# Rebalanced one-hot work between the Scalar and Vector engines, new order for the graph phase on three engines, and warm-up matmuls

A Trainium2 kernel in raw Bass, reviewed for correctness before it was run.

## The reference

~~~python
import numpy as np
import jax
import jax.numpy as jnp
def _softmax(x, axis=-1):
    return jax.nn.softmax(x, axis=axis)
def _gelu(x):
    return jax.nn.gelu(x, approximate=True)
def _silu(x):
    return jax.nn.silu(x)
def _sigmoid(x):
    return jax.nn.sigmoid(x)
def _layernorm(x, axis=-1, eps=1e-05):
    m = jnp.mean(x, axis=axis, keepdims=True)
    v = jnp.var(x, axis=axis, keepdims=True)
    return (x - m) / jnp.sqrt(v + eps)
def _scatter_add(tgt, idx, src, axis=0):
    return tgt.at[idx].add(src)
def _segment_sum(src, seg, n):
    return jax.ops.segment_sum(src, seg, n)
kernel_name = 'mk_gnn_ffn_d1_gnn_r32_2cafde'
def setup_inputs(seed: int=0):
    np.random.seed(seed)
    _w = jnp.asarray
    def _rec_inputs():
        import jax
        import jax.numpy as jnp
        _gk = jax.random.key(seed)
        x = -6.415e-05 + 1 * jax.random.normal(jax.random.fold_in(_gk, 1), (625, 512), jnp.float32)
        src = jax.random.randint(jax.random.fold_in(_gk, 2), (10000,), 0, 625, jnp.int32)
        dst = jnp.minimum((625 * jax.random.uniform(jax.random.fold_in(_gk, 3), (10000,)) ** 2.0).astype(jnp.int32), 19999)
        _o = jnp.argsort(dst, stable=True)
        src = src[_o]
        dst = dst[_o]
        return (x, src, dst)
    x, src, dst = _rec_inputs()
    def _L0_gnn_setup():
        import jax, jax.numpy as jnp
        import numpy as np
        N = 625
        E_RAND = 4375
        D_IN = 512
        D_OUT = 512
        SLOPE = 0.2
        key = jax.random.key(seed)
        k1, k2, k3, k4 = jax.random.split(key, 4)
        nodes = jax.random.normal(k1, (N, D_IN), dtype=jnp.float32)
        ei = jax.random.randint(k2, (2, E_RAND), 0, N, dtype=jnp.int64)
        loops = jnp.arange(N, dtype=jnp.int64)
        edge_index = jnp.concatenate([ei, jnp.stack([loops, loops])], axis=1)
        W = jax.random.normal(k3, (D_IN, D_OUT), dtype=jnp.float32) * (1.0 / np.sqrt(D_IN))
        b_w = jnp.zeros((D_OUT,), dtype=jnp.float32)
        a = jax.random.normal(k4, (2 * D_OUT,), dtype=jnp.float32) * (1.0 / np.sqrt(2 * D_OUT))
        b_a = jnp.zeros((), dtype=jnp.float32)
        return {'nodes': nodes, 'edge_index': edge_index, 'W': W, 'b_w': b_w, 'a': a, 'b_a': b_a}
    _L0_gnn_all = _L0_gnn_setup()
    _L0_gnn_in = {k: v for k, v in _L0_gnn_all.items() if k in ('W', 'b_w', 'a', 'b_a')}
    del _L0_gnn_all
    def _L0_ffn_setup():
        import jax, jax.numpy as jnp
        import numpy as np
        DIM, DEPTH, MULT = (512, 3, 4)
        E = 2 ** DEPTH
        HID = MULT * DIM
        B, S = (4, 1024)
        def _leaf_probs(flat_x, rw, rb):
            n_tok = flat_x.shape[0]
            leaf = jnp.ones((n_tok, 1), dtype=flat_x.dtype)
            for d in range(DEPTH):
                off, n = (2 ** d - 1, 2 ** d)
                logits = flat_x @ rw[off:off + n].T + rb[off:off + n]
                p = jax.nn.sigmoid(logits)
                leaf = (leaf[:, :, None] * jnp.stack([1.0 - p, p], axis=2)).reshape(n_tok, 2 * n)
            return leaf
        key = jax.random.key(seed)
        ks = jax.random.split(key, 7)
        sd = 1.0 / np.sqrt(DIM)
        sh = 1.0 / np.sqrt(HID)
        return {'x': jax.random.normal(ks[0], (B, S, DIM), dtype=jnp.float32), 'rw': jax.random.normal(ks[1], (E - 1, DIM), dtype=jnp.float32) * sd, 'rb': jax.random.normal(ks[2], (E - 1,), dtype=jnp.float32) * sd, 'w1': jax.random.normal(ks[3], (E, DIM, HID), dtype=jnp.float32) * sd, 'b1': jax.random.normal(ks[4], (E, HID), dtype=jnp.float32) * sd, 'w2': jax.random.normal(ks[5], (E, HID, DIM), dtype=jnp.float32) * sh, 'b2': jax.random.normal(ks[6], (E, DIM), dtype=jnp.float32) * sh}
    _L0_ffn_all = _L0_ffn_setup()
    _L0_ffn_in = {k: v for k, v in _L0_ffn_all.items() if k in ('rw', 'rb', 'w1', 'b1', 'w2', 'b2')}
    del _L0_ffn_all
    return {'x': x, 'src': src, 'dst': dst, 'L0_gnn_W': _L0_gnn_in['W'], 'L0_gnn_b_w': _L0_gnn_in['b_w'], 'L0_gnn_a': _L0_gnn_in['a'], 'L0_gnn_b_a': _L0_gnn_in['b_a'], 'L0_ffn_rw': _L0_ffn_in['rw'], 'L0_ffn_rb': _L0_ffn_in['rb'], 'L0_ffn_w1': _L0_ffn_in['w1'], 'L0_ffn_b1': _L0_ffn_in['b1'], 'L0_ffn_w2': _L0_ffn_in['w2'], 'L0_ffn_b2': _L0_ffn_in['b2']}
def reference(x, src, dst, L0_gnn_W, L0_gnn_b_w, L0_gnn_a, L0_gnn_b_a, L0_ffn_rw, L0_ffn_rb, L0_ffn_w1, L0_ffn_b1, L0_ffn_w2, L0_ffn_b2):
    import jax
    import jax.numpy as jnp
    def _L0_gnn_ref(nodes, edge_index, W, b_w, a, b_a):
        import jax, jax.numpy as jnp
        import numpy as np
        N = 625
        E_RAND = 4375
        D_IN = 512
        D_OUT = 512
        SLOPE = 0.2
        h = nodes @ W + b_w
        src = edge_index[0]
        dst = edge_index[1]
        s_dst = h @ a[:D_OUT]
        s_src = h @ a[D_OUT:]
        e = jax.nn.leaky_relu(s_dst[dst] + s_src[src] + b_a, negative_slope=SLOPE)
        w = jnp.exp(e)
        denom = jax.ops.segment_sum(w, dst, num_segments=N)
        alpha = w / denom[dst]
        out = jax.ops.segment_sum(alpha[:, None] * h[src], dst, num_segments=N)
        return out
    def _L0_ffn_ref(x, rw, rb, w1, b1, w2, b2):
        import jax, jax.numpy as jnp
        import numpy as np
        DIM, DEPTH, MULT = (512, 3, 4)
        E = 2 ** DEPTH
        HID = MULT * DIM
        B, S = (4, 1024)
        def _leaf_probs(flat_x, rw, rb):
            n_tok = flat_x.shape[0]
            leaf = jnp.ones((n_tok, 1), dtype=flat_x.dtype)
            for d in range(DEPTH):
                off, n = (2 ** d - 1, 2 ** d)
                logits = flat_x @ rw[off:off + n].T + rb[off:off + n]
                p = jax.nn.sigmoid(logits)
                leaf = (leaf[:, :, None] * jnp.stack([1.0 - p, p], axis=2)).reshape(n_tok, 2 * n)
            return leaf
        b, s, dim = x.shape
        flat_x = x.reshape(b * s, dim)
        leaf_probs = _leaf_probs(flat_x, rw, rb)
        h = jnp.einsum('nd,edh->neh', flat_x, w1) + b1[None]
        h = jax.nn.gelu(h, approximate=False)
        y = jnp.einsum('neh,ehd->ned', h, w2) + b2[None]
        out = jnp.einsum('ned,ne->nd', y, leaf_probs)
        return out.reshape(b, s, dim)
    edge_index = jnp.stack([src, dst])
    x = x + _L0_gnn_ref(_layernorm(x, axis=-1), edge_index, L0_gnn_W, L0_gnn_b_w, L0_gnn_a, L0_gnn_b_a)
    x = x + _L0_ffn_ref(_layernorm(x, axis=-1)[None], L0_ffn_rw, L0_ffn_rb, L0_ffn_w1, L0_ffn_b1, L0_ffn_w2, L0_ffn_b2)[0]
    return x
_drawn_inputs = setup_inputs
def setup_inputs(seed=0):
    import zlib
    import numpy as np
    out = dict(_drawn_inputs(seed))
    spreads = {'L0_gnn_b_w': (0.0, 0.1)}
    factors = {'L0_ffn_rb': 8.0, 'L0_ffn_b1': 4.556, 'L0_ffn_b2': 6.472}
    for name, (base, spread) in spreads.items():
        noise = np.random.default_rng([zlib.crc32(name.encode()), seed]).standard_normal(out[name].shape)
        drawn = base * np.exp(spread * noise) if base else spread * noise
        out[name] = jnp.asarray(drawn.astype(out[name].dtype))
    for name, factor in factors.items():
        out[name] = (out[name] * factor).astype(out[name].dtype)
    return out
~~~

## The kernel before

This version passed the check below.

Parts that the change does not touch are left out, as marked.

~~~python
from contextlib import ExitStack
import concourse.bass as bass
from concourse import mybir
ALU = mybir.AluOpType
ACT = mybir.ActivationFunctionType
F32 = mybir.dt.float32
F32R = mybir.dt.float32r
F16 = mybir.dt.float16
I32 = mybir.dt.int32
P = 128
N = 625
TB = 125
NB = N // TB
D = 512
DK = D // P
E = 8
HID = 2048
HT = HID // P
CW = 512
CH = HID // CW
TC = CW // P
NP = N + 1
HALVES = ((0, 314), (314, 312))
ROUND_DOWN = 0.4375
UNITS = 2 * HT
PIECES = DK + TC
EPS = 1e-5
SLOPE = 0.2
FLT_MAX = 3.4028234663852886e38
EDGES = 10000
EC = EDGES // TB
LO_N = 313
OW = 314
SW = 626
FIELD = 4096.0
FIELD_BITS = 12
STEP = 4
OH_STEPS = 3
GROUPS = (7, 7, 6)
ACT_ROWS = (1, 1, 2, 2) + (1,) * 16
CONSTS = 8
assert sum(GROUPS) * STEP == EC and max(GROUPS) * STEP * TB < FIELD
def gnn_ffn_kernel(nc, x, src, dst, w_gnn, b_w, a_vec, b_a, rw_t, rb, w1, b1_t, w2, b2, out):
    with ExitStack() as ctx:
        def sb(scope, name, shape, dt=F32):
            return scope.enter_context(nc.sbuf_tensor(name, shape, dt))
        def sem(name):
            return ctx.enter_context(nc.semaphore(name))
        y_ps = ctx.enter_context(nc.psum_tensor("y_ps", [P, NB, 512], F32))
        r_ps = ctx.enter_context(nc.psum_tensor("r_ps", [P, 3, 512], F32))
        acc = sb(ctx, "acc", [TB, NB, D])
        xn = sb(ctx, "xn", [TB, NB, D])
        xt_hi = sb(ctx, "xt_hi", [P, DK, NP], F32R)
        xt_lo = sb(ctx, "xt_lo", [P, DK, NP], F32R)
        ident = sb(ctx, "ident", [P, P])
        stats = sb(ctx, "stats", [TB, NB, 6])
        moments = sb(ctx, "moments", [TB, NB, 2])
        var_eps = sb(ctx, "var_eps", [TB, NB])
        minus_half = sb(ctx, "minus_half", [TB, NB])
        rstd = sb(ctx, "rstd", [TB, NB])
        leaf = sb(ctx, "leaf", [TB, NB, E])
        rb_col = sb(ctx, "rb_col", [7, 1])
        rb_neg = sb(ctx, "rb_neg", [7, 1])
        e_neg_t = sb(ctx, "e_neg_t", [7, NP])
        one_plus = sb(ctx, "one_plus", [TB, NB, 7])
        prob = sb(ctx, "prob", [TB, NB, 7, 2])
        pair = sb(ctx, "pair", [TB, NB, 4])
# ... lines 68 to 72 left out
        with ExitStack() as gnn:
            wg_raw = w_raw[0][:, 0:DK, :]
            count = sb(gnn, "count", [TB, NB, 2, OW], I32)
            hg_hi = sb(gnn, "hg_hi", [TB, NB, D], F32R)
            hg_lo = sb(gnn, "hg_lo", [TB, NB, D], F32R)
            h = xn[:, 0:2, :]
            a_bc = xn[:, 2:4, :]
            bw_bc = xn[:, 4, :]
            rwt = sb(gnn, "rwt", [P, DK, P])
            rwt_hi = sb(gnn, "rwt_hi", [P, DK, P], F32R)
            rwt_lo = sb(gnn, "rwt_lo", [P, DK, P], F32R)
            ba_bc = sb(gnn, "ba_bc", [TB, 1])
            s_dst = sb(gnn, "s_dst", [TB, NB])
# ... lines 86 to 88 left out
            s_bc = sb(gnn, "s_bc", [TB, NP])
            ex_lin = sb(gnn, "ex_lin", [TB, NB, NP])
            ex_sl = sb(gnn, "ex_sl", [TB, 2, NP])
            scratch = ex_sl[:, 0, 0:D]
            diag = ex_sl[:, 1, 0:N].rearrange("p (b n) -> p b n", b=NB)
            ones_f = sb(gnn, "ones_f", [TB, TB])
            iota_src = sb(gnn, "iota_src", [TB, SW], F16)
            edge_i = sb(gnn, "edge_i", [TB, 2, EC], I32)
            edge_f = sb(gnn, "edge_f", [TB, 2, EC])
# ... lines 98 to 101 left out
            dst_val_neg = sb(gnn, "dst_val_neg", [TB, EC])
            distance = sb(gnn, "distance", [TB, 2, OW], F16)
            neg_mean = sb(gnn, "neg_mean", [TB, NB])
            shift = sb(gnn, "shift", [TB, NB])
            count_up = sb(gnn, "count_up", [TB, NB, OW], I32)
            count_dn = sb(gnn, "count_dn", [TB, NB, OW], I32)
            den = sb(gnn, "den", [TB, NB])
            den_safe = sb(gnn, "den_safe", [TB, NB])
            rden = sb(gnn, "rden", [TB, NB])
            with ExitStack() as early:
                wg_hi = sb(early, "wg_hi", [P, DK, D], F32R)
                wg_lo = sb(early, "wg_lo", [P, DK, D], F32R)
                oh_src = sb(early, "oh_src", [TB, OH_STEPS * STEP, SW], F16)
                oh_dst = sb(early, "oh_dst", [TB, OH_STEPS * STEP, OW], F16)
            with ExitStack() as late:
                attn_hi = sb(late, "attn_hi", [TB, NB, NP], F32R)
                attn_lo = sb(late, "attn_lo", [TB, NB, NP], F32R)
        w_raw.append(sb(ctx, "w_raw1", [P, PIECES, CW]))
# ... lines 120 to 194 left out
        def _(sp):
            sp.dma_start(edge_i[:, 0, :], src.rearrange("(p c) -> p c", c=EC)).then_inc(edges_in, 16)
            sp.dma_start(edge_i[:, 1, :], dst.rearrange("(p c) -> p c", c=EC)).then_inc(edges_in, 16)
            sp.dma_start(acc[:], x.rearrange("(b p) d -> p b d", p=TB)).then_inc(x_in, 16)
            sp.dma_start(wg_raw, w_gnn.rearrange("(k p) n -> p k n", p=P)).then_inc(wg_in, 16)
            def load_chunk(e, c):
                slot = c % 2
# ... lines 202 to 209 left out
            sp.dma_start(ba_bc[:], b_a.partition_broadcast(TB)).then_inc(vec_in, 16)
            sp.wait_ge(wg_ready, DK)
            load_chunk(0, 0)
            sp.wait_ge(consts_ready, CONSTS)
            sp.dma_start(rwt[:, :, 0:7], rw_t.rearrange("p (k n) -> p k n", k=DK)).then_inc(ffn_vec_in, 16)
            sp.dma_start(rb_col[:], rb.rearrange("(p n) -> p n", n=1)).then_inc(ffn_vec_in, 16)
            sp.dma_start(b1_sb[:], b1_t).then_inc(ffn_vec_in, 16)
# ... lines 217 to 234 left out
        def _(pool):
            pool.iota(iota_src[:], [[1, SW]], base=0, channel_multiplier=0,
                      allow_small_or_imprecise_dtypes=True).then_inc(iota_ready, 1)
            pool.memset(ident[:], 0.0).then_inc(pool_seq, 1)
            pool.wait_ge(pool_seq, 1)
# ... lines 240 to 250 left out
            pool.tensor_tensor(rstd[:], var_eps[:], minus_half[:], ALU.pow).then_inc(rstd_ready, 1)
            for k in range(DK):
                pool.wait_ge(wg_hi_ready, k + 1)
                pool.tensor_tensor(wg_lo[:, k, :], wg_raw[:, k, :], wg_hi[:, k, :].bitcast(F32),
                                   ALU.subtract).then_inc(wg_ready, 1)
            for jb in range(NB):
                pool.wait_ge(count_up_ready, jb + 1)
                pool.tensor_copy(count[:, jb, 1, :], count_up[:, jb, :]).then_inc(up_added, 1)
            def weight_lo(*pieces):
                for m in pieces:
# ... lines 261 to 270 left out
            pool.tensor_tensor(rwt_lo[:], rwt[:], rwt_hi[:].bitcast(F32), ALU.subtract).then_inc(rt_ready, 1)
            for gr in (1, 2):
                for jb in range(NB):
                    pool.wait_ge(up_added, NB * (gr - 1) + jb + 1)
                    pool.wait_ge(count_up_ready, NB * gr + jb + 1)
                    pool.tensor_tensor(count[:, jb, 1, :], count[:, jb, 1, :], count_up[:, jb, :],
                                       ALU.add).then_inc(up_added, 1)
                    pool.wait_ge(counts_read, NB * gr + jb + 1)
                    if gr == 2:
                        pool.wait_ge(dn_added, jb + 1)
                    pool.tensor_tensor(count[:, jb, 0, :], count[:, jb, 0, :], count_dn[:, jb, :],
# ... lines 282 to 290 left out
        @block.scalar
        def _(act):
            def normalize(b):
                act.activation(xn[:, b, :], acc[:, b, :], ACT.Identity, bias=shift[:, b:b + 1],
                               scale=rstd[:, b:b + 1]).then_inc(xn_ready, 1)
            def transposed_hi(*blocks):
                for i in blocks:
                    b = i % NB
                    act.wait_ge(tp_done, i + 1)
                    act.activation(xt_hi[:, :, b * TB:(b + 1) * TB],
                                   r_ps[:, TP_BANK[i], 0:DK * TB].rearrange("p (k n) -> p k n", k=DK),
                                   ACT.Copy).then_inc(xt_hi_ready, 1)
            def far(*steps):
                for i in steps:
                    if i >= OH_STEPS:
                        act.wait_ge(oh_used, i - (OH_STEPS - 1))
                    for r in range(ACT_ROWS[i]):
                        n = sum(ACT_ROWS[:i]) + r
                        c = STEP - ACT_ROWS[i] + r
                        col = slice(STEP * i + c, STEP * i + c + 1)
                        if n >= 2:
                            act.wait_ge(oh_far_ready, n - 1)
                        act.activation(distance[:, n % 2, :], iota_src[:, 0:OW], ACT.Abs,
                                       bias=dst_lo_neg[:, col]).then_inc(distance_ready, 1)
                        act.wait_ge(distance_ready, n + 1)
                        act.activation(oh_dst[:, i % OH_STEPS * STEP + c, :], distance[:, n % 2, :], ACT.Relu,
                                       bias=dst_val[:, col], scale=dst_val_neg[:, col]).then_inc(oh_far_ready, 1)
            def upper_counts(gr):
                for jb in range(NB):
                    if jb < NB - 1:
                        act.wait_ge(cnt_done, (NB - 1) * gr + jb + 1)
                    else:
                        act.wait_ge(oh_used, sum(GROUPS[:gr + 1]))
                    if gr >= 1 and jb == 0:
                        act.wait_ge(counts_read, NB * gr)
                        act.wait_ge(up_added, NB * gr)
                    act.activation(count_up[:, jb, :], y_ps[0:TB, jb, 0:OW], ACT.Copy, scale=1.0 / FIELD,
                                   bias=-ROUND_DOWN).then_inc(count_up_ready, 1)
            def weight_hi(*pieces):
                for m in pieces:
                    act.activation(w_hi[0][:, m, :], w_raw[0][:, m, :], ACT.Copy).then_inc(w_hi_ready, 1)
            def h_hi_part(b):
                act.wait_ge(hg_ready, b + 1)
                act.activation(hg_hi[:, b, :], h[:, b % 2, :], ACT.Copy).then_inc(hg_hi_ready, 1)
            def exponentials(jb):
                act.activation(ex_lin[:, jb, :], s_bc[:], ACT.Exp, bias=s_src_b[:, jb:jb + 1]).then_inc(ex_ready, 1)
                if jb >= 2:
                    act.wait_ge(ex_max, jb - 1)
                act.activation(ex_sl[:, jb % 2, :], s_bc[:], ACT.Exp, bias=s_src_s[:, jb:jb + 1],
                               scale=SLOPE).then_inc(ex_ready, 1)
            act.wait_ge(iota_ready, 1)
            act.wait_ge(keys_ready, 1)
            far(0, 1, 2, 3)
            act.wait_ge(shift_ready, 1)
            for b in range(NB):
                normalize(b)
            far(4, 5)
            transposed_hi(0, 1, 2)
            act.wait_ge(wg_in, 16)
            for k in range(DK):
                act.activation(wg_hi[:, k, :], wg_raw[:, k, :], ACT.Copy).then_inc(wg_hi_ready, 1)
                if k == 1:
                    transposed_hi(3, 4)
            far(6, 7, 8)
            upper_counts(0)
            far(9)
            h_hi_part(0)
            far(10)
            h_hi_part(1)
            act.wait_ge(w_in[0], 32)
            weight_hi(0, 1)
            far(11)
            h_hi_part(2)
            weight_hi(2, 3)
            far(12)
            h_hi_part(3)
            weight_hi(4, 5)
            far(13)
            h_hi_part(4)
            weight_hi(6, 7)
            act.wait_ge(ffn_vec_in, 48)
            act.activation(rwt_hi[:], rwt[:], ACT.Copy).then_inc(rt_hi_ready, 1)
            far(14)
            act.wait_ge(sbc_done, 1)
            act.wait_ge(consts_ready, CONSTS)
            act.activation(s_bc[:, 0:4 * TB], r_ps[0:TB, 1, 0:4 * TB], ACT.Copy).then_inc(sbc_copied, 1)
            act.activation(s_bc[:, 4 * TB:N], r_ps[0:TB, 2, 0:TB], ACT.Copy).then_inc(sbc_copied, 1)
            far(15)
            upper_counts(1)
            far(16)
            act.wait_ge(sbc_copied, 2)
            act.wait_ge(scores_ready, 1)
            exponentials(0)
            far(17)
            exponentials(1)
            far(18)
            exponentials(2)
            far(19)
            exponentials(3)
            exponentials(4)
            upper_counts(2)
            for jb in range(NB):
                act.wait_ge(attn_ready, jb + 1)
                act.activation(attn_hi[:, jb, :], ex_lin[:, jb, :], ACT.Copy).then_inc(attn_hi_ready, 1)
            for b in range(NB - 1):
                act.wait_ge(shift_ready, 2 + b)
                normalize(b)
                if b >= 1:
                    transposed_hi(NB + b - 1)
            transposed_hi(NB + 3, NB + 4)
            act.wait_ge(rb_ready, 1)
            for hf, (n0, nw) in enumerate(HALVES):
                act.wait_ge(router_done, hf + 1)
                w = min(nw, N - n0)
                act.activation(e_neg_t[:, n0:n0 + w], y_ps[0:7, hf, 0:w], ACT.Exp, bias=rb_neg[:],
                               scale=-1.0).then_inc(e_neg_ready, 1)
            def expert(e, last):
                act.wait_ge(b1_ready, e + 1)
                for c in range(CH):
                    for t in range(TC):
                        j = TC * c + t
                        for hf, (n0, nw) in enumerate(HALVES):
                            u = 2 * j + hf
                            act.wait_ge(h_done, e * UNITS + u + 1)
                            if j >= 2:
                                act.wait_ge(h_ready, e * UNITS + u - 3)
                            act.activation(g[:, j % 2, n0:n0 + nw], r_ps[:, u % 3, 0:nw], ACT.Gelu,
                                           bias=b1_now[:, j:j + 1]).then_inc(gelu_done, 1)
                        if last and c == CH - 1:
                            continue
                        for m in (2 * t, 2 * t + 1):
                            s = (c + 1) % 2
                            if m == 0:
                                act.wait_ge(w_in[s], e * (32 * CH // 2) + 32 * ((c + 1) // 2 + 1))
                            if c == CH - 1 and m == PIECES - 1:
                                act.wait_ge(gelu_done, e * UNITS + UNITS)
                            act.activation(w_hi[s][:, m, :], w_raw[s][:, m, :], ACT.Copy).then_inc(w_hi_ready, 1)
                if not last:
                    act.activation(b1_now[:], b1_sb[:, bass.ds(e * HT + HT, HT)], ACT.Copy).then_inc(b1_ready, 1)
            act.activation(b1_now[:], b1_sb[:, 0:HT], ACT.Copy).then_inc(b1_ready, 1)
            with act.Fori(0, E - 1) as e:
                expert(e, False)
            expert(E - 1, True)
        @block.vector
        def _(dve):
# ... lines 436 to 444 left out
            def transposed_lo(i):
                b = i % NB
                dve.wait_ge(xt_hi_ready, i + 1)
                dve.tensor_tensor(xt_lo[:, :, b * TB:(b + 1) * TB],
                                  r_ps[:, TP_BANK[i], 0:DK * TB].rearrange("p (k n) -> p k n", k=DK),
                                  xt_hi[:, :, b * TB:(b + 1) * TB].bitcast(F32), ALU.subtract).then_inc(xt_ready, 1)
            def one_hot_step(i):
                if i >= OH_STEPS:
                    dve.wait_ge(oh_used, i - (OH_STEPS - 1))
                for c in range(STEP):
                    s = i % OH_STEPS * STEP + c
                    col = slice(i * STEP + c, i * STEP + c + 1)
                    one_hot = dve.tensor_scalar(oh_src[:, s, :], iota_src[:], edge_f[:, 0, col], None, ALU.is_equal)
                    if c >= STEP - ACT_ROWS[i]:
                        one_hot.then_inc(oh_ready, 1)
                        continue
                    dve.tensor_scalar(oh_dst[:, s, :], iota_src[:, 0:OW], dst_lo[:, col], dst_val[:, col],
                                      ALU.is_equal, ALU.mult).then_inc(oh_ready, 1)
            def lower_count(gr, jb):
                dve.wait_ge(count_up_ready, NB * gr + jb + 1)
                low = count[:, jb, 0, :] if gr == 0 else count_dn[:, jb, :]
                dve.scalar_tensor_tensor(low, count_up[:, jb, :], -FIELD, y_ps[0:TB, jb, 0:OW],
                                         ALU.mult, ALU.add).then_inc(counts_read, 1)
            def scores(b):
                dve.wait_ge(hg_done, b + 1)
                if b >= 2:
                    dve.wait_ge(hg_lo_ready, b - 1)
                dve.tensor_tensor(h[:, b % 2, :], r_ps[0:TB, (b + 2) % 3, :], bw_bc, ALU.add).then_inc(hg_ready, 1)
                dve.wait_ge(hg_ready, b + 1)
                for s, half in ((s_dst, 0), (s_src, 1)):
                    dve.tensor_tensor_reduce(out=scratch, in0=h[:, b % 2, :], in1=a_bc[:, half, :], scale=1.0,
                                             scalar=0.0, op0=ALU.mult, op1=ALU.add,
                                             accum_out=s[:, b:b + 1]).then_inc(dve_seq, 1)
                    dve.wait_ge(dve_seq, landed())
            def exp_max(jb):
                dve.wait_ge(ex_ready, 2 * jb + 2)
                dve.tensor_tensor(ex_lin[:, jb, :], ex_lin[:, jb, :], ex_sl[:, jb % 2, :], ALU.max).then_inc(ex_max, 1)
            dve.wait_ge(edges_in, 32)
            dve.tensor_copy(edge_f[:], edge_i[:]).then_inc(dve_seq, 1)
            dve.wait_ge(dve_seq, landed())
            dve.tensor_scalar(upper[:], edge_f[:, 1, :], float(LO_N), None, ALU.is_ge).then_inc(dve_seq, 1)
            dve.wait_ge(dve_seq, landed())
            dve.scalar_tensor_tensor(dst_lo[:], upper[:], -float(LO_N), edge_f[:, 1, :], ALU.mult,
                                     ALU.add).then_inc(dve_seq, 1)
            landed()
            dve.tensor_scalar(dst_val[:], upper[:], FIELD - 1.0, 1.0, ALU.mult, ALU.add).then_inc(dve_seq, 1)
            landed()
            dve.wait_ge(dve_seq, seq[0])
            dve.tensor_scalar(dst_lo_neg[:], dst_lo[:], -1.0, None, ALU.mult)
            dve.tensor_scalar(dst_val_neg[:], dst_val[:], -1.0, None, ALU.mult).then_inc(keys_ready, 1)
            dve.wait_ge(iota_ready, 1)
            one_hot_step(0)
            one_hot_step(1)
            dve.wait_ge(x_in, 16)
            for b in range(NB):
                dve.bn_stats(stats[:, b, :], acc[:, b, :]).then_inc(dve_seq, 1)
                landed()
            dve.wait_ge(dve_seq, seq[0])
            for b in range(NB):
                dve.bn_aggr(moments[:, b, :], stats[:, b, :]).then_inc(dve_seq, 1)
                landed()
            dve.wait_ge(dve_seq, seq[0])
            dve.tensor_scalar(var_eps[:], moments[:, :, 1], EPS, None, ALU.add).then_inc(ve_ready, 1)
            one_hot_step(2)
            dve.wait_ge(rstd_ready, 1)
            dve.scalar_tensor_tensor(shift[:], moments[:, :, 0], -1.0, rstd[:], ALU.mult, ALU.mult).then_inc(shift_ready, 1)
            for i in range(3, 6):
                one_hot_step(i)
            for b in range(3):
                transposed_lo(b)
            one_hot_step(6)
            transposed_lo(3)
            transposed_lo(4)
            one_hot_step(7)
            one_hot_step(8)
            for jb in range(NB):
                lower_count(0, jb)
            dve.wait_ge(vec_in, 64)
            for b in range(NB):
                one_hot_step(9 + b)
                scores(b)
            for b in range(NB):
                dve.tensor_scalar(diag[:, b, :], ident[0:TB, 0:TB], s_dst[:, b:b + 1], None,
                                  ALU.mult).then_inc(diag_ready, 1)
            dve.tensor_scalar(s_src_b[:], s_src[:], ba_bc[:, 0:1], None, ALU.add).then_inc(dve_seq, 1)
            dve.wait_ge(dve_seq, landed())
            dve.tensor_scalar(s_src_s[:], s_src_b[:], SLOPE, None, ALU.mult).then_inc(scores_ready, 1)
            one_hot_step(14)
            one_hot_step(15)
            for jb in range(NB):
                lower_count(1, jb)
            one_hot_step(16)
            one_hot_step(17)
            exp_max(0)
            one_hot_step(18)
            exp_max(1)
            one_hot_step(19)
            for jb in range(2, NB):
                exp_max(jb)
            def weights(jb):
                dve.wait_ge(up_added, 2 * NB + jb + 1)
                dve.wait_ge(dn_added, NB + jb + 1)
                w = ex_lin[:, jb, :].rearrange("p (f n) -> p f n", f=2)
                dve.scalar_tensor_tensor(w, w, FLT_MAX, count[:, jb, :, 0:LO_N], ALU.min, ALU.mult).then_inc(attn_ready, 1)
            def weights_lo(jb):
                dve.wait_ge(attn_hi_ready, jb + 1)
                dve.tensor_tensor(attn_lo[:, jb, :], ex_lin[:, jb, :], attn_hi[:, jb, :].bitcast(F32),
                                  ALU.subtract).then_inc(attn_lo_ready, 1)
            dve.wait_ge(dn_added, NB)
            lower_count(2, 0)
            for jb in range(NB):
                if jb + 1 < NB:
                    lower_count(2, jb + 1)
                if jb == 1:
                    dve.wait_ge(oh_used, sum(GROUPS))
                if jb >= 1:
                    weights_lo(jb - 1)
# ... lines 562 to 565 left out
            def second_layernorm(b):
                dve.wait_ge(agg_done, b + 1)
                dve.scalar_tensor_tensor(acc[:, b, :], y_ps[0:TB, b, :], rden[:, b:b + 1], acc[:, b, :],
                                         ALU.mult, ALU.add).then_inc(y_added, 1)
                dve.wait_ge(y_added, b + 1)
# ... lines 571 to 573 left out
                dve.tensor_scalar(var_eps[:, b:b + 1], moments[:, b, 1:2], EPS, None, ALU.add).then_inc(ve_ready, 1)
            def denominators(first, last):
                blocks = slice(first, last)
                dve.wait_ge(den_read, last)
                dve.scalar_tensor_tensor(den_safe[:, blocks], den[:, blocks], 0.0, den[:, blocks],
                                         ALU.is_equal, ALU.add).then_inc(dve_seq, 1)
# ... lines 580 to 582 left out
            for b in range(3):
                dve.wait_ge(den_done, b + 1)
                dve.tensor_copy(den[:, b:b + 1], r_ps[0:TB, b, 0:1]).then_inc(den_read, 1)
            denominators(0, 3)
            for b in range(3):
                second_layernorm(b)
            dve.wait_ge(den_done, NB)
            for ib in (3, 4):
                dve.tensor_copy(den[:, ib:ib + 1], r_ps[0:TB, 0, 2 * ib:2 * ib + 1]).then_inc(den_read, 1)
            denominators(3, NB)
            second_layernorm(3)
# ... lines 594 to 601 left out
            def leaf_probabilities():
                dve.wait_ge(tree_done, 1)
                dve.tensor_scalar(one_plus[:], y_ps[0:TB, 2, 0:8 * NB].rearrange("p (b n) -> p b n", b=NB)[:, :, 0:7], 1.0,
                                  None, ALU.add).then_inc(tree_read, 1)
                dve.wait_ge(tree_read, 1)
# ... lines 607 to 619 left out
                dve.wait_ge(dve_seq, seq[0])
            def expert(e, first, last):
                for c in range(CH):
                    for t in range(TC):
                        j = TC * c + t
                        for hf, (n0, nw) in enumerate(HALVES):
                            u = 2 * j + hf
                            cols = slice(n0, n0 + nw)
                            dve.wait_ge(gelu_done, e * UNITS + u + 1)
                            if hf == 0 and j >= 2:
                                dve.wait_ge(l2_done, e * (HT - 1) + j - 1)
                            dve.tensor_copy(h_hi[:, j % 2, cols], g[:, j % 2, cols]).then_inc(h_hi_ready, 1)
                            dve.wait_ge(h_hi_ready, e * UNITS + u + 1)
                            dve.tensor_tensor(h_lo[:, j % 2, cols], g[:, j % 2, cols],
                                              h_hi[:, j % 2, cols].bitcast(F32), ALU.subtract).then_inc(h_ready, 1)
                        if first and j == 0:
                            leaf_probabilities()
                        if 2 <= j < 2 + NB:
# ... lines 638 to 641 left out
                            dve.scalar_tensor_tensor(acc[:, b, :], b2_bc[:, bass.ds(e, 1), :].rearrange("p e d -> p (e d)"),
                                                     leaf[:, b, bass.ds(e, 1)], acc[:, b, :],
                                                     ALU.mult, ALU.add).then_inc(b2_added, 1)
                        if last and c == CH - 1:
                            continue
                        for m in (2 * t, 2 * t + 1):
# ... lines 648 to 652 left out
                for b in range(NB):
                    dve.wait_ge(y_done, e * NB + b + 1)
                    dve.scalar_tensor_tensor(acc[:, b, :], y_ps[0:TB, b, :], leaf[:, b, bass.ds(e, 1)], acc[:, b, :],
                                             ALU.mult, ALU.add).then_inc(y_added, 1)
            expert(0, True, False)
            with dve.Fori(1, E - 1) as e:
                expert(e, False, False)
            expert(E - 1, False, True)
        @block.tensor
        def _(pe):
# ... lines 663 to 666 left out
            def transpose_block(i):
                b = i % NB
                pe.wait_ge(xn_ready, i + 1)
                for k in range(DK):
                    m = pe.transpose(r_ps[:, TP_BANK[i], k * TB:(k + 1) * TB], xn[:, b, k * P:(k + 1) * P],
                                     ident[0:TB, 0:TB])
                m.then_inc(tp_done, 1)
            def count_chunk(i, c, jb, start=False, stop=False):
                s = i % OH_STEPS * STEP + c
                return pe.matmul(y_ps[0:TB, jb, 0:OW], oh_src[:, s, jb * TB:(jb + 1) * TB], oh_dst[:, s, :],
                                 start=start, stop=stop)
            def count_first_step():
                for c in range(STEP):
                    pe.wait_ge(oh_ready, c + 1)
                    if c == STEP - ACT_ROWS[0]:
                        pe.wait_ge(oh_far_ready, ACT_ROWS[0])
                    for jb in range(NB):
                        m = count_chunk(0, c, jb, start=c == 0)
                m.then_inc(oh_used, 1)
            def count_steps(*steps, gr, first=False, last=False):
                i = steps[-1]
                pe.wait_ge(oh_ready, (i + 1) * STEP)
                pe.wait_ge(oh_far_ready, sum(ACT_ROWS[:i + 1]))
                for jb in range(NB):
                    if gr >= 1 and first:
                        pe.wait_ge(counts_read, NB * (gr - 1) + jb + 1)
                    for i in steps:
                        for c in range(STEP):
                            m = count_chunk(i, c, jb, start=first and c == 0, stop=last and i == steps[-1] and c == STEP - 1)
                    if last and jb < NB - 1:
                        m.then_inc(cnt_done, 1)
                m.then_inc(oh_used, len(steps))
            def hidden_graph(b):
                if b < 3:
                    pe.wait_ge(xt_ready, b + 3)
                else:
                    pe.wait_ge(hg_ready, b - 2)
                for k in range(DK):
                    cols = slice(b * TB, (b + 1) * TB)
                    m = product(r_ps[0:TB, (b + 2) % 3, :], (xt_hi[:, k, cols], xt_lo[:, k, cols]),
                                (wg_hi[:, k, :], wg_lo[:, k, :]), k == 0, k == DK - 1)
                m.then_inc(hg_done, 1)
            pe.wait_ge(consts_ready, CONSTS)
            count_first_step()
            for i in range(1, 4):
                count_steps(i, gr=0)
            for b in range(3):
                transpose_block(b)
            count_steps(4, gr=0)
            for b in (3, 4):
                pe.wait_ge(xt_ready, b - 2)
                transpose_block(b)
            count_steps(5, gr=0)
            count_steps(6, gr=0, last=True)
            pe.wait_ge(wg_ready, DK)
            for b in range(NB):
                hidden_graph(b)
                count_steps(7 + b, gr=1, first=b == 0)
            count_steps(12, gr=1)
            pe.wait_ge(hg_ready, NB - 1)
            for b in range(NB):
                pe.wait_ge(diag_ready, b + 1)
                m = pe.matmul(r_ps[0:TB, 1 + b // 4, (b % 4) * TB:(b % 4 + 1) * TB], ones_f[:], diag[:, b, :],
                              start=True, stop=True)
            m.then_inc(sbc_done, 1)
            count_steps(13, gr=1, last=True)
            count_steps(14, gr=2, first=True)
            for i in range(15, 18):
                count_steps(i, gr=2)
            count_steps(18, 19, gr=2, last=True)
            def attend(ib, jb, parts):
                cols = slice(ib * TB, (ib + 1) * TB)
                if 0 in parts:
                    pe.matmul(y_ps[0:TB, ib, :], attn_hi[:, jb, cols], hg_hi[:, jb, :], start=jb == 0, stop=False)
                    m = pe.matmul(y_ps[0:TB, ib, :], attn_hi[:, jb, cols], hg_lo[:, jb, :], start=False, stop=False)
                if 1 in parts:
                    m = pe.matmul(y_ps[0:TB, ib, :], attn_lo[:, jb, cols], hg_hi[:, jb, :], start=False,
                                  stop=jb == NB - 1)
                return m
            def denominator(ib, jb, out_ap):
                return pe.matmul(out_ap, ex_lin[:, jb, ib * TB:(ib + 1) * TB], ones_f[:, 0:2],
                                 start=jb == 0, stop=jb == NB - 1)
            pe.wait_ge(hg_lo_ready, NB)
            pe.wait_ge(sbc_copied, 2)
            for jb in range(NB):
                pe.wait_ge(attn_ready, jb + 1)
                for ib in range(3):
                    m = denominator(ib, jb, r_ps[0:TB, ib, 0:2])
                    if jb == NB - 1:
                        m.then_inc(den_done, 1)
                pe.wait_ge(attn_hi_ready, jb + 1)
                for ib in range(3):
                    pe.wait_ge(counts_read, 2 * NB + ib + 1)
                    attend(ib, jb, (0,))
                pe.wait_ge(attn_lo_ready, jb + 1)
# ... lines 762 to 766 left out
            for ib in (3, 4):
                for jb in range(NB):
                    m = denominator(ib, jb, r_ps[0:TB, 0, 2 * ib:2 * ib + 2])
                m.then_inc(den_done, 1)
            pe.wait_ge(counts_read, 3 * NB)
            for jb in range(NB):
                m = attend(3, jb, (0, 1))
# ... lines 774 to 782 left out
            def router(hf):
                n0, nw = HALVES[hf]
                pe.wait_ge(y_added, hf + 1)
                for k in range(DK):
                    cols = slice(n0, n0 + nw)
                    m = product(y_ps[:, hf, 0:nw], (rwt_hi[:, k, :], rwt_lo[:, k, :]),
                                (xt_hi[:, k, cols], xt_lo[:, k, cols]), k == 0, k == DK - 1)
                m.then_inc(router_done, 1)
            pe.wait_ge(xt_ready, NB + 1)
            transpose_block(NB + 3)
            def tree():
                pe.wait_ge(y_added, 3)
                pe.wait_ge(e_neg_ready, 2)
                for b in range(NB):
                    m = pe.transpose(y_ps[0:TB, 2, 8 * b:8 * b + 7], e_neg_t[:, b * TB:(b + 1) * TB], ident[0:7, 0:7])
                m.then_inc(tree_done, 1)
            def hidden(e, j, halves=(0, 1)):
                s, t = (j // TC) % 2, j % TC
                if t == 0:
                    pe.wait_ge(w_ready, e * (CH * PIECES) + PIECES * (j // TC) + DK)
                for hf in halves:
                    n0, nw = HALVES[hf]
# ... lines 805 to 813 left out
            def output(e, j):
                s, t = (j // TC) % 2, j % TC
                pe.wait_ge(w_ready, e * (CH * PIECES) + PIECES * (j // TC) + DK + t + 1)
                pe.wait_ge(h_ready, e * UNITS + 2 * j + 2)
                if j == 0:
# ... lines 819 to 849 left out
TP_BANK = (0, 1, 2, 0, 1, 1, 2, 0, 1, 2)
def kernel(x, src, dst, L0_gnn_W, L0_gnn_b_w, L0_gnn_a, L0_gnn_b_a, L0_ffn_rw, L0_ffn_rb, L0_ffn_w1, L0_ffn_b1,
# ... lines 852 to 865 left out
    for name, value in ins.items():
        value = np.ascontiguousarray(value)
        arrays[f"in_{name}"] = value
        args[name] = nc.dram_tensor(f"in_{name}", value.shape, mybir.dt.from_np(value.dtype), kind="ExternalInput").ap()
    args["out"] = nc.dram_tensor("out_x", (N, D), F32, kind="ExternalOutput").ap()
# ... lines 871 to 874 left out
~~~

## The change

The change shortens the graph-attention phase. It gives the Scalar engine more one-hot rows in the early steps and none in steps 7, 8, 18 and 19. It spreads the first layernorm's statistics among the one-hot steps, and it runs the first count group almost to its end before the transposes. It also starts the first attention rounding before the last upper count is read, and issues nine throwaway matmuls on the iota tile so that the tensor engine's clock is up when real work arrives.

~~~diff
--- before.py
+++ after.py
@@ -36,9 +36,10 @@
 FIELD_BITS = 12
 STEP = 4
 OH_STEPS = 3
 GROUPS = (7, 7, 6)
-ACT_ROWS = (1, 1, 2, 2) + (1,) * 16
+ACT_ROWS = (1, 1, 2, 2, 2, 1, 1, 0, 0) + (1,) * 9 + (0,) * 2
+WARM_UP = 9
 CONSTS = 8
 assert sum(GROUPS) * STEP == EC and max(GROUPS) * STEP * TB < FIELD
 def gnn_ffn_kernel(nc, x, src, dst, w_gnn, b_w, a_vec, b_a, rw_t, rb, w1, b1_t, w2, b2, out):
     with ExitStack() as ctx:
@@ -314,19 +315,24 @@
                                        bias=dst_lo_neg[:, col]).then_inc(distance_ready, 1)
                         act.wait_ge(distance_ready, n + 1)
                         act.activation(oh_dst[:, i % OH_STEPS * STEP + c, :], distance[:, n % 2, :], ACT.Relu,
                                        bias=dst_val[:, col], scale=dst_val_neg[:, col]).then_inc(oh_far_ready, 1)
+            def upper_count(gr, jb):
+                if jb < NB - 1:
+                    act.wait_ge(cnt_done, (NB - 1) * gr + jb + 1)
+                else:
+                    act.wait_ge(oh_used, sum(GROUPS[:gr + 1]))
+                if gr >= 1 and jb == 0:
+                    act.wait_ge(counts_read, NB * gr)
+                    act.wait_ge(up_added, NB * gr)
+                act.activation(count_up[:, jb, :], y_ps[0:TB, jb, 0:OW], ACT.Copy, scale=1.0 / FIELD,
+                               bias=-ROUND_DOWN).then_inc(count_up_ready, 1)
             def upper_counts(gr):
                 for jb in range(NB):
-                    if jb < NB - 1:
-                        act.wait_ge(cnt_done, (NB - 1) * gr + jb + 1)
-                    else:
-                        act.wait_ge(oh_used, sum(GROUPS[:gr + 1]))
-                    if gr >= 1 and jb == 0:
-                        act.wait_ge(counts_read, NB * gr)
-                        act.wait_ge(up_added, NB * gr)
-                    act.activation(count_up[:, jb, :], y_ps[0:TB, jb, 0:OW], ACT.Copy, scale=1.0 / FIELD,
-                                   bias=-ROUND_DOWN).then_inc(count_up_ready, 1)
+                    upper_count(gr, jb)
+            def attention_hi(jb):
+                act.wait_ge(attn_ready, jb + 1)
+                act.activation(attn_hi[:, jb, :], ex_lin[:, jb, :], ACT.Copy).then_inc(attn_hi_ready, 1)
             def weight_hi(*pieces):
                 for m in pieces:
                     act.activation(w_hi[0][:, m, :], w_raw[0][:, m, :], ACT.Copy).then_inc(w_hi_ready, 1)
             def h_hi_part(b):
@@ -339,39 +345,28 @@
                 act.activation(ex_sl[:, jb % 2, :], s_bc[:], ACT.Exp, bias=s_src_s[:, jb:jb + 1],
                                scale=SLOPE).then_inc(ex_ready, 1)
             act.wait_ge(iota_ready, 1)
             act.wait_ge(keys_ready, 1)
-            far(0, 1, 2, 3)
-            act.wait_ge(shift_ready, 1)
-            for b in range(NB):
-                normalize(b)
-            far(4, 5)
-            transposed_hi(0, 1, 2)
+            far(0, 1, 2, 3, 4, 5, 6)
             act.wait_ge(wg_in, 16)
             for k in range(DK):
                 act.activation(wg_hi[:, k, :], wg_raw[:, k, :], ACT.Copy).then_inc(wg_hi_ready, 1)
-                if k == 1:
-                    transposed_hi(3, 4)
-            far(6, 7, 8)
+            act.wait_ge(shift_ready, 1)
+            for b in range(NB):
+                normalize(b)
+            transposed_hi(0, 1, 2)
             upper_counts(0)
-            far(9)
-            h_hi_part(0)
-            far(10)
-            h_hi_part(1)
+            transposed_hi(3, 4)
+            far(9, 10)
             act.wait_ge(w_in[0], 32)
-            weight_hi(0, 1)
-            far(11)
-            h_hi_part(2)
-            weight_hi(2, 3)
-            far(12)
-            h_hi_part(3)
-            weight_hi(4, 5)
-            far(13)
-            h_hi_part(4)
-            weight_hi(6, 7)
+            for b in range(NB):
+                h_hi_part(b)
+                if b >= 1:
+                    weight_hi(2 * b - 2, 2 * b - 1)
+                if b < NB - 1:
+                    far(11 + b)
             act.wait_ge(ffn_vec_in, 48)
             act.activation(rwt_hi[:], rwt[:], ACT.Copy).then_inc(rt_hi_ready, 1)
-            far(14)
             act.wait_ge(sbc_done, 1)
             act.wait_ge(consts_ready, CONSTS)
             act.activation(s_bc[:, 0:4 * TB], r_ps[0:TB, 1, 0:4 * TB], ACT.Copy).then_inc(sbc_copied, 1)
             act.activation(s_bc[:, 4 * TB:N], r_ps[0:TB, 2, 0:TB], ACT.Copy).then_inc(sbc_copied, 1)
@@ -381,18 +376,16 @@
             act.wait_ge(sbc_copied, 2)
             act.wait_ge(scores_ready, 1)
             exponentials(0)
             far(17)
-            exponentials(1)
-            far(18)
-            exponentials(2)
-            far(19)
-            exponentials(3)
-            exponentials(4)
-            upper_counts(2)
-            for jb in range(NB):
-                act.wait_ge(attn_ready, jb + 1)
-                act.activation(attn_hi[:, jb, :], ex_lin[:, jb, :], ACT.Copy).then_inc(attn_hi_ready, 1)
+            for jb in range(1, NB):
+                exponentials(jb)
+            for jb in range(NB - 1):
+                upper_count(2, jb)
+            attention_hi(0)
+            upper_count(2, NB - 1)
+            for jb in range(1, NB):
+                attention_hi(jb)
             for b in range(NB - 1):
                 act.wait_ge(shift_ready, 2 + b)
                 normalize(b)
                 if b >= 1:
@@ -493,37 +486,39 @@
             dve.tensor_scalar(dst_lo_neg[:], dst_lo[:], -1.0, None, ALU.mult)
             dve.tensor_scalar(dst_val_neg[:], dst_val[:], -1.0, None, ALU.mult).then_inc(keys_ready, 1)
             dve.wait_ge(iota_ready, 1)
             one_hot_step(0)
-            one_hot_step(1)
-            dve.wait_ge(x_in, 16)
-            for b in range(NB):
+            for b in range(NB):
+                if b < 4:
+                    one_hot_step(1 + b)
+                if b == 0:
+                    dve.wait_ge(x_in, 16)
                 dve.bn_stats(stats[:, b, :], acc[:, b, :]).then_inc(dve_seq, 1)
                 landed()
             dve.wait_ge(dve_seq, seq[0])
             for b in range(NB):
                 dve.bn_aggr(moments[:, b, :], stats[:, b, :]).then_inc(dve_seq, 1)
                 landed()
             dve.wait_ge(dve_seq, seq[0])
             dve.tensor_scalar(var_eps[:], moments[:, :, 1], EPS, None, ALU.add).then_inc(ve_ready, 1)
-            one_hot_step(2)
+            one_hot_step(5)
             dve.wait_ge(rstd_ready, 1)
             dve.scalar_tensor_tensor(shift[:], moments[:, :, 0], -1.0, rstd[:], ALU.mult, ALU.mult).then_inc(shift_ready, 1)
-            for i in range(3, 6):
-                one_hot_step(i)
+            one_hot_step(6)
+            one_hot_step(7)
+            one_hot_step(8)
             for b in range(3):
                 transposed_lo(b)
-            one_hot_step(6)
+            for jb in range(NB):
+                lower_count(0, jb)
             transposed_lo(3)
             transposed_lo(4)
-            one_hot_step(7)
-            one_hot_step(8)
-            for jb in range(NB):
-                lower_count(0, jb)
             dve.wait_ge(vec_in, 64)
-            for b in range(NB):
-                one_hot_step(9 + b)
+            one_hot_step(9)
+            for b in range(NB):
                 scores(b)
+                if b < NB - 1:
+                    one_hot_step(10 + b)
             for b in range(NB):
                 dve.tensor_scalar(diag[:, b, :], ident[0:TB, 0:TB], s_dst[:, b:b + 1], None,
                                   ALU.mult).then_inc(diag_ready, 1)
             dve.tensor_scalar(s_src_b[:], s_src[:], ba_bc[:, 0:1], None, ALU.add).then_inc(dve_seq, 1)
@@ -696,8 +691,10 @@
                     if last and jb < NB - 1:
                         m.then_inc(cnt_done, 1)
                 m.then_inc(oh_used, len(steps))
             def hidden_graph(b):
+                if b == 0:
+                    pe.wait_ge(wg_ready, DK)
                 if b < 3:
                     pe.wait_ge(xt_ready, b + 3)
                 else:
                     pe.wait_ge(hg_ready, b - 2)
@@ -705,21 +702,21 @@
                     cols = slice(b * TB, (b + 1) * TB)
                     m = product(r_ps[0:TB, (b + 2) % 3, :], (xt_hi[:, k, cols], xt_lo[:, k, cols]),
                                 (wg_hi[:, k, :], wg_lo[:, k, :]), k == 0, k == DK - 1)
                 m.then_inc(hg_done, 1)
+            pe.wait_ge(iota_ready, 1)
+            for _ in range(WARM_UP):
+                pe.matmul(r_ps[0:TB, 1, :], iota_src[:, 0:TB], iota_src[:, 0:512], start=True, stop=True)
             pe.wait_ge(consts_ready, CONSTS)
             count_first_step()
-            for i in range(1, 4):
+            for i in range(1, 6):
                 count_steps(i, gr=0)
             for b in range(3):
                 transpose_block(b)
-            count_steps(4, gr=0)
+            count_steps(6, gr=0, last=True)
             for b in (3, 4):
                 pe.wait_ge(xt_ready, b - 2)
                 transpose_block(b)
-            count_steps(5, gr=0)
-            count_steps(6, gr=0, last=True)
-            pe.wait_ge(wg_ready, DK)
             for b in range(NB):
                 hidden_graph(b)
                 count_steps(7 + b, gr=1, first=b == 0)
             count_steps(12, gr=1)
~~~

## The check

The check is the build for the chip, then a run in the instruction-level simulator with its race detector on. The run must end, and the outputs must be finite and agree with the reference within bounds. The ways it can end:

A. it passes
B. a data race: two accesses to the same memory (SBUF, PSUM or DRAM) that nothing orders, a PSUM bank conflict among them
C. a semaphore race: a wait that different increments can meet, or an increment or clear that is not ordered with a wait and can change what the wait sees
D. deadlock or hang: instructions wait on each other for ever, whether the build finds the cycle, the simulator stops, or the run times out
E. NaN or inf turns up in an output or on the way
F. wrong values: finite, but they differ from the reference by more than the check allows
G. a read of memory that was never written or still holds another tile's data, or an access out of bounds
H. the build refuses the kernel: no space, an operand or instruction that the hardware rules do not allow, or a check of the builder such as low-precision accumulation
I. the chip stops the program with an error

## The review, before the run

**Row bookkeeping.** `ACT_ROWS` still has 20 entries (9 + 9 + 2).
- Prefix sums are 10 after step 6, still 10 after step 8, then one more per step up to 19 after step 17.
- `far` is called for exactly the steps with a nonzero entry: 0–6, 9, 10, 11–14, 15, 16, 17.
- `one_hot_step` gives four `oh_ready` increments per step whatever the split, so `(i + 1) * STEP` holds. `oh_far_ready` waits use the same prefix sums.
- A row that changes owner between steps i-3 and i is guarded on both engines by `wait_ge(oh_used, i - (OH_STEPS - 1))`.
- `distance` is still protected by `wait_ge(oh_far_ready, n - 1)`.

**Deadlock, first group.** PE runs steps 0–5 before any transpose.
- ACT's `far(0..6)` needs `oh_used` of at most 4. DVE's steps 7 and 8 need 5 and 6. All of these come from PE steps before the transposes.
- `shift` needs only step 5 (`oh_used` 3) and the pool's `rstd`, so `normalize` can follow.
- `count_steps(6)` needs `oh_ready` 28 and far 10, both issued earlier.
- `upper_counts(0)` needs `cnt_done` 1–4 and `oh_used` 7.
- Transposes 3 and 4 need `xt_ready` 1 and 2, which DVE gives before `lower_count(0, ·)`.

**Deadlock, second group.**
- `far(10)` needs `oh_used` 8, from step 7, which needs far 10 and `counts_read` 1–5.
- `far(11)`–`far(14)` need 9–12. Step 11 on PE needs far 13, which is `far(11)`, and `hg_ready` 2.
- `scores(2)` needs `hg_lo_ready` 1, hence `h_hi_part(0)`. That now sits behind `w_in[0]`, whose load depends on `wg_ready` and the vector loads and not on any score.
- The relative order of `h_hi_part` and `weight_hi` is unchanged, so the pool's consumption order still fits.

**Deadlock, third group.**
- `far(17)` needs `oh_used` 15. DVE steps 18 and 19 need 16 and 17, which require far 17 and 18, already produced.
- `attention_hi(0)` needs `weights(0)`. That needs upper counts 0 and 1 of group 2, since DVE runs `lower_count(2, 1)` first, and the pool's adds for block 0. It does not need upper count 4.
- `weights_lo(1)` waits for `attention_hi(1)`, which follows `upper_count(2, 4)`. That waits only on `oh_used` 20.

**Memory reuse.** This is the place that deserves the least trust: `attention_hi(0)` now precedes ACT's `oh_used` 20 wait, and `late` reuses `early` space.
- `attn_hi` is 5·626·4 = 12520 bytes per partition. `wg_hi` plus `wg_lo` take 16384, so it covers only those.
- Their PE reads finished before `hg_done` 5, which reaches ACT through `hg_ready` 5.
- `attn_lo` does reach `oh_src`, but DVE keeps its own `wait_ge(oh_used, sum(GROUPS))` before the first `weights_lo`.
- `h`, `a_bc` and `bw_bc` live in `xn`. `h` is written after `hg_done`, behind all five transposes in PE order. The loads' wait falls in omitted lines, but the semaphores are unchanged.

**PSUM.**
- Warm-up matmuls write `r_ps` bank 1, partitions 0–124, 512 fp32, exactly one bank. No other engine touches `r_ps` then.
- The next writer of that bank is `transpose_block(1)` on the same engine. The Trainium skill's TensorE page says matmuls start and complete in program order.
- Bank reuse holds: transposes go to 0, 1, 2, 0, 1, and hidden products to 2, 0, 1, 2, 0 behind `xt_ready` 3–5 and `hg_ready` 1–2.
- `attend` on banks 0–2 waits for `counts_read` 11–13 while ACT may still read bank 4. Banks 3 and 4 wait for 15.

**Warm-up operands.** `iota_src` is fully written before `iota_ready`. The shapes are [125,125] and [125,512], in F16 like the count products. The results are finite and never read.

**Numerics.** Both engines produce exactly 0, 1 or 4096 in `oh_dst`. The groups stay 7/7/6 with the same start and stop flags, so the sums are the same.

**Semaphores.** No visible semaphore gains a second incrementing engine; PE only becomes another waiter on `iota_ready`.

Chances: A 90%, B 4%, C 1%, D 2%, E 0.5%, F 1%, G 0.5%, H 0.7%, I 0.3%.
Forecast: A.

## The result

The version passed the check.

## Which parts matter

Each of these was run through the same check:

- the change without its part at lines 347 to 394 (from `far(4, 5)`) of the kernel before: failed with a data race ("RaceCondition: Single-core race (core 0) / READ(distance) without proper synchronization with prior op WRITE(distance) which is Activation instruction #30, but this READ is only synchronized with Activation instructions through #19. / Prior Instruction I-342 : ACT Activation wait:S[oh_far_ready]>=5 out=[dt.float16@distance_set:[[628, 125], [1, 314]]] in=[dt.float16@iota_src_set:[[626, 125], [1, 314]], dt.float32@dst_lo_neg_set+18:[[80, 125], [1, 1]], 1, 0] func=ActivationFunctionType.Abs  update:S[distance_ready]++1")
- the change without its part at lines 700 to 711 (from `if b < 3:`) of the kernel before: deadlocked ("DeadlockException: Deadlock detected! / simulate(): machine quiescent with 32 timeline(s) still parked — deadlock: /   core 0 I-181: parked on SemWait { wait: SyncWait { sync_type: semaphore, id: 126, ant_name: Some("count_up_ready"), wait_mode: sem_ge_imm, wait_value: Some(5), wait_reg: None }, receive_overhead_ns: 35 }")

## Why

The version holds because every one-hot row is built once, by the engine that owns it, and every step is counted once on PE, in orders that agree. Two runs with a part left out show what breaks otherwise.

**Each row runs once.** `far` computes its waits from the absolute row number `n`: `act.wait_ge(oh_far_ready, n - 1)` and `act.wait_ge(distance_ready, n + 1)`. These guard a row only on its first pass.

The run without lines 347 to 394 shows this. Its report fits ACT having already run the new `far(0, 1, 2, 3, 4, 5, 6)` when the old `far(4, 5)` came.
- The new call is 10 rows, so 20 activations. Four `wg_hi` copies and five `normalize` calls follow, so activation #30 is the first of the repeated step 4.
- There `n` is 6, which gives the printed `oh_far_ready` wait of 5 and column 18.
- Its Relu waits for `distance_ready` 7, but #19, the Abs of row 9, had already brought the semaphore to 10. Nothing ordered that read after write #30, so the detector reported a race.

**PE supplies `oh_used` before DVE needs it.** DVE runs `one_hot_step(8)` before `transposed_lo(0)`. Step 8 waits for `oh_used` 6. PE's fourth transpose waits for `xt_ready` 1, from `transposed_lo(0)`. So six steps must be counted before that transpose. `count_first_step()` and `for i in range(1, 6)` give six, and `count_steps(6, gr=0, last=True)` adds a seventh before it.

The run without lines 700 to 711 went back to `range(1, 4)`, so steps 4 and 5 were never counted. In code order:
- PE counts steps 0 to 3 and step 6, which makes five, and then waits for `xt_ready` 1.
- DVE stands earlier, at step 8, waiting for `oh_used` 6, with `transposed_lo(0)` behind it.
- ACT waits in `upper_count(0, 4)` for `oh_used` 7.
- The printed waiter on `count_up_ready` 5 then fits the pool's `jb` = 4 trip, since DVE has not reached `lower_count`.

That part also held the only `wg_ready` wait left in PE's printed code. The deadlock came first, so the run says nothing about that wait.

**`attention_hi(0)` ahead of the last upper count.** `attn_hi` takes 12520 bytes per partition and, if the two scopes are laid out in listed order, lies inside the 16384 bytes of `wg_hi` and `wg_lo`. PE's last reads of those reach ACT through `hg_done` and `act.wait_ge(hg_ready, b + 1)` with `b` = 4. On that layout `attn_lo` does overlap `oh_src`, and DVE keeps `dve.wait_ge(oh_used, sum(GROUPS))` before the first `weights_lo`.

One block is also safe for progress. If the left-out lines call `weights(jb)` in trip `jb`, `weights(0)` needs no upper count beyond block 1. Moving `attention_hi(3)` ahead as well would deadlock. `weights(3)` would stand behind `lower_count(2, 4)`, which needs the upper count that ACT had not yet issued (not run).

**Slots and banks.** A row that changes owner, such as step 7's fourth row (ACT's in step 4, now DVE's), is guarded by `oh_used` 5, which means that step 4 has been counted. The warm-up products fill one bank of `r_ps`. The next writer of that bank is PE itself, and their results are never read.

**Not settled.** No run isolates the warm-up, the early `attention_hi(0)`, or the spread of `bn_stats`. Only one of the 32 parked timelines is printed.

## On a chip

The pass does not show that the warm-up does its work. By the Trainium skill's TensorE page, cold back-to-back 512-column products start about 427 ns apart, so nine last about 3.8 µs against a free-running 3.4 µs activity window, and an idle stretch of about one window until `consts_ready` would throttle the clock again. Whether the clock is up when the counts begin, and whether the whole change is faster, is not run.

## The review in hindsight

The forecast was right. The deciding step was to trace `oh_used` against each engine's order: "DVE's steps 7 and 8 need 5 and 6. All of these come from PE steps before the transposes." The second partial run breaks exactly that supply and deadlocks.

The row check, "`far` is called for exactly the steps with a nonzero entry", covers the other run, where step 4 came round again and its absolute waits were already met. The review did not spell out that the waits in `far` guard a row only if it is issued once.

It named the early `attention_hi(0)` as the place of least trust and closed it with byte counts and the `hg_ready` wait. The pass agrees with this, though no run tests that place alone.

## What to carry to other kernels

When steps are reordered on several engines, write out each engine's order and check that every semaphore value is produced before the producer itself waits on anything that the consumer does behind its own wait for that value; here two uncounted steps left the pipeline parked. Where wait values come from an absolute step or row number, check that each number is issued once, because on a repeat the old value already meets the wait and a race can follow. Edits to the issue order of the producing and counting engines belong together: with either of these two parts left out, the kernel failed.
